# A change to a kernel

A Trainium2 kernel in Tile. Each change is traced through the code before it is run; then its result is given, and at the end why.

## The inputs

From the reference program:

~~~python
kernel_name = 'mk_conv_preact_d4_conv_nhwc128_35ac63'
~~~

The reference program's inputs, by name, type and shape:

~~~text
x: float32 [4, 56, 56, 128]
L0_conv_wq: float32 [128, 128]
L0_conv_bq: float32 [128]
L0_conv_wk: float32 [128, 128]
L0_conv_bk: float32 [128]
L0_conv_wv: float32 [128, 128]
L0_conv_bv: float32 [128]
L0_conv_wo: float32 [128, 128]
L0_conv_bo: float32 [128]
L0_conv_w1: float32 [128, 512]
L0_conv_b1: float32 [512]
L0_conv_w2: float32 [512, 128]
L0_conv_b2: float32 [128]
L0_conv_g1: float32 [128]
L0_conv_be1: float32 [128]
L0_conv_g2: float32 [128]
L0_conv_be2: float32 [128]
L1_conv_We: float32 [128, 256]
L1_conv_be: float32 [128]
L1_conv_Wn: float32 [128, 256]
L1_conv_bn: float32 [128]
L2_conv_wK: float32 [2, 1, 32, 16, 16, 2]
L2_conv_wKs: float32 [32, 1]
L2_conv_bKs: float32 [32]
L2_conv_wQ: float32 [2, 1, 32, 16, 16, 2]
L2_conv_wQs: float32 [32, 1]
L2_conv_bQs: float32 [32]
L2_conv_wV: float32 [2, 1, 32, 16, 16, 2]
L2_conv_wVs: float32 [32, 1]
L2_conv_bVs: float32 [32]
L2_conv_wP: float32 [2, 32, 1, 32, 32, 2]
L2_conv_wPs: float32 [1, 32]
L2_conv_bPs: float32 [1]
L2_conv_wM0: float32 [2, 1, 1, 32, 32, 2]
L2_conv_wM0s: float32 [1, 1]
L2_conv_bM0s: float32 [1]
L2_conv_wM1: float32 [2, 1, 1, 32, 32, 2]
L2_conv_wM1s: float32 [1, 1]
L2_conv_bM1s: float32 [1]
L2_conv_norm_g: float32 [6]
L2_conv_norm_b: float32 [6]
L3_conv_W: float32 [128, 128, 3, 1]
L3_conv_b: float32 [128]
~~~

## The kernel

This version passes the check below. Parts that the changes do not touch are left out, as marked.

~~~python
import math
from contextlib import ExitStack
import numpy as np
import concourse.bacc as bacc
import concourse.bass as bass
import concourse.tile as tile
from concourse import mybir
from concourse.bass_utils import run_bass_kernel_spmd
F32 = mybir.dt.float32
AF = mybir.ActivationFunctionType
ALU = mybir.AluOpType
AX = mybir.AxisListType
PSUM = bass.MemoryType.PSUM
DRAM = bass.MemoryType.DRAM
P = 128
B = 4
HH = 56
TOK = HH * HH
NB = 448
NBLK = TOK // NB
WIN = 49
NPAIR = TOK // (2 * WIN)
KC = 112
NKC = TOK // KC
HEADS = 32
def bc(ap, axis, n):
    ap = ap.unsqueeze(axis)
    shape = list(ap.shape)
    shape[axis] = n
    return ap.to_broadcast(shape)
def blk(j):
    return slice(j * NB, (j + 1) * NB)
class Env:
    pass
def host_constants():
    f = np.float32
    c = {}
    c["ident"] = np.eye(P, dtype=f)
# ... lines 39 to 50 left out
def make_consts(k, pool):
    nc = k.nc
    k.nident = pool.tile([P, P], F32, name="c_nident")
    nc.vector.tensor_scalar_mul(k.nident, k.ident, -1.0)
    k.ones = pool.tile([P, P], F32, name="c_ones")
    nc.vector.memset(k.ones, 1.0)
# ... lines 57 to 62 left out
def l0_host(i):
    f = np.float32
    w = {n: i["L0_conv_" + n] for n in ("wq", "wk", "wv", "wo", "w1")}
    for n in ("bq", "bk", "bv", "bo", "b2", "g1", "be1", "g2", "be2"):
# ... lines 67 to 69 left out
    for n in "qk":
        wt = np.zeros((P, 2, P), f)
        bt = np.zeros((P, 2), f)
        for p in range(2):
            for j in range(2):
                h = 2 * p + j
                wt[:, p, 64 * j:64 * j + 32] = i["L0_conv_w" + n][:, 32 * h:32 * h + 32]
# ... lines 77 to 80 left out
        w["w" + n + "2"] = wt
        w["b" + n + "2"] = bt
    return {"w0_" + n: v for n, v in w.items()}
def load_weights(k, pool, I, prefix, w=None, only=None, but=()):
    w = w or Env()
    for n, ap in I.items():
# ... lines 87 to 91 left out
def window_order(x):
    x = np.roll(x, (-3, -3), (1, 2)).reshape(B, 8, 7, 8, 7, P)
    return x.transpose(0, 5, 1, 3, 2, 4).reshape(B, P, TOK)
def group_norm_stats(k, pool, psum, xt, tag):
    nc = k.nc
    st = pool.tile([P, NBLK, 6], F32, tag=tag + "st", name="gn_st")
    for j in range(NBLK):
        nc.vector.bn_stats(st[:, j, :], xt[:, blk(j)])
    mv = pool.tile([P, 2], F32, tag=tag + "mv", name="gn_mv")
    nc.vector.bn_aggr(mv, st.rearrange("p a b -> p (a b)"))
    ps = psum.tile([P, 512], F32, tag="mm", name="gn_ps")
    nc.tensor.matmul(ps[:, 0:1], k.g4, mv[:, 0:1], start=True, stop=True)
    mr = pool.tile([P, 2], F32, tag=tag + "mr", name="gn_mr")
    nc.vector.tensor_copy(mr[:, 0:1], ps[:, 0:1])
    t = pool.tile([P, 1], F32, tag=tag + "t", name="gn_t")
    nc.vector.tensor_sub(t, mv[:, 0:1], mr[:, 0:1])
    nc.vector.tensor_mul(t, t, t)
    nc.vector.tensor_add(t, t, mv[:, 1:2])
    ps2 = psum.tile([P, 512], F32, tag="mm", name="gn_ps2")
    nc.tensor.matmul(ps2[:, 0:1], k.g4, t, start=True, stop=True)
    nc.scalar.activation(t, ps2[:, 0:1], AF.Sqrt, bias=k.eps)
    nc.vector.reciprocal(mr[:, 1:2], t)
    return mr
def apply_norm(k, out, xt, mr):
    k.nc.vector.tensor_scalar(out, xt, mr[:, 0:1], mr[:, 1:2], ALU.subtract, ALU.mult)
def layer_norm(k, pool, psum, src, dst, g, be):
    nc = k.nc
    for j0 in range(0, NBLK, 4):
        js = list(range(j0, min(j0 + 4, NBLK)))
        n = 32 * len(js)
        pv = psum.tile([P, 512], F32, tag="acc", name="ln_pv")
        for q, j in enumerate(js):
            pm = psum.tile([P, 512], F32, tag="mm", name="ln_pm")
            nc.tensor.matmul(pm[:, :NB], k.ones_c, src[:, blk(j)], start=True, stop=True)
            nc.vector.tensor_sub(dst[:, blk(j)], src[:, blk(j)], pm[:, :NB])
            sq = pool.tile([P, NB], F32, tag="sq", name="ln_sq", bufs=2)
            nc.scalar.activation(sq, dst[:, blk(j)], AF.Square)
            nc.tensor.matmul(pv[32 * q:32 * q + 32, :NB], k.ones_c[:, 0:32], sq, start=True, stop=True)
        r = pool.tile([P, NB], F32, tag="rs", name="ln_r", bufs=2)
        nc.scalar.activation(r[:n], pv[:n, :NB], AF.Sqrt, bias=k.eps[:n])
        nc.vector.reciprocal(r[:n], r[:n])
        for q, j in enumerate(js):
            pb = psum.tile([P, 512], F32, tag="mm", name="ln_pb")
            nc.tensor.matmul(pb[:, :NB], k.ones[32 * q:32 * q + 1, :], r[32 * q:32 * q + 1, :], start=True, stop=True)
            nc.vector.scalar_tensor_tensor(dst[:, blk(j)], dst[:, blk(j)], g, pb[:, :NB], ALU.mult, ALU.mult)
            nc.scalar.activation(dst[:, blk(j)], dst[:, blk(j)], AF.Identity, bias=be)
def evac(k, i, out, ps, bias):
    if i % 2:
        k.nc.scalar.activation(out, ps, AF.Identity, bias=bias)
    else:
        k.nc.vector.tensor_scalar_add(out, ps, bias)
def copy(k, i, out, ps):
    if i % 2:
        k.nc.scalar.copy(out, ps)
    else:
        k.nc.vector.tensor_copy(out, ps)
def window_attention(k, w, xw, xf):
    nc, tc = k.nc, k.tc
    scale = 1.0 / math.sqrt(32.0)
    with ExitStack() as es:
        big = es.enter_context(tc.tile_pool(name="w_big", bufs=1))
        wk = es.enter_context(tc.tile_pool(name="w_wk", bufs=2))
        ps_s = es.enter_context(tc.tile_pool(name="w_ps_s", bufs=1, space=PSUM))
        psum = es.enter_context(tc.tile_pool(name="w_ps", bufs=2, space=PSUM))
        mr = group_norm_stats(k, wk, psum, xw, "g")
        xg = big.tile([P, TOK], F32, name="w_xg")
        apply_norm(k, xg, xw, mr)
        qT = big.tile([P, TOK], F32, name="w_qT")
        kT = big.tile([P, TOK], F32, name="w_kT")
        for j in range(NBLK):
            for i, (dst, wt, bias) in enumerate(((qT, w.wq, w.bq), (kT, w.wk, w.bk))):
                pm = psum.tile([P, 512], F32, tag="mm", name="w_pm")
                nc.tensor.matmul(pm[:, :NB], wt, xg[:, blk(j)], start=True, stop=True)
                evac(k, i, dst[:, blk(j)], pm[:, :NB], bias)
        T2 = 2 * WIN
        v = big.tile([T2, NPAIR, P], F32, name="w_v")
        for p0 in range(0, NPAIR, 4):
            pm = psum.tile([P, 512], F32, tag="mm", name="w_pv")
            for i in range(4):
                nc.tensor.matmul(pm[:T2, i * P:(i + 1) * P], xg[:, (p0 + i) * T2:(p0 + i + 1) * T2], w.wv,
                                 start=True, stop=True)
            copy(k, p0 // 4, v[:, p0:p0 + 4, :].rearrange("p a c -> p (a c)"), pm[:T2, :])
        oT = big.tile([P, TOK], F32, name="w_oT")
        for p0 in range(0, NPAIR, 4):
            t0 = p0 * T2
            ss = ps_s.tile([T2, 4, 512], F32, name="w_ss")
            for i in range(4):
                ts = slice(t0 + i * T2, t0 + (i + 1) * T2)
                for h in range(4):
                    hs = slice(32 * h, 32 * h + 32)
                    nc.tensor.matmul(ss[:, h, i * T2:(i + 1) * T2], qT[hs, ts], kT[hs, ts], start=True, stop=True)
            sm = wk.tile([T2, 4, 4, T2], F32, name="w_sm")
            mask = bc(bc(k.wmask, 1, 4), 1, 4)
            nc.vector.tensor_add(sm, ss[:, :, :4 * T2].rearrange("p h (i t) -> p h i t", i=4), mask)
            smf = sm.rearrange("p h i t -> p (h i) t")
            red = wk.tile([T2, 16], F32, tag="red", name="w_max")
            nc.vector.tensor_reduce(red, smf, AX.X, ALU.max)
            nc.gpsimd.tensor_sub(smf, smf, bc(red, 2, T2))
            nc.scalar.activation(smf, smf, AF.Exp, scale=scale)
            den = wk.tile([T2, 16], F32, tag="den", name="w_den")
            nc.vector.tensor_reduce(den, smf, AX.X, ALU.add)
            nc.vector.reciprocal(den, den)
            nc.gpsimd.tensor_mul(smf, smf, bc(den, 2, T2))
            po = psum.tile([P, 512], F32, tag="mm", name="w_po")
            for i in range(4):
                pt = psum.tile([P, 4, P], F32, tag="acc", name="w_pt")
                for h in range(4):
                    nc.tensor.transpose(pt[:T2, h, :T2], sm[:, h, i, :], k.ident[:T2, :T2])
                pT = wk.tile([T2, 4, T2], F32, name="w_pT")
                copy(k, i, pT, pt[:T2, :, :T2])
                for h in range(4):
                    hs = slice(32 * h, 32 * h + 32)
                    nc.tensor.matmul(po[hs, i * T2:(i + 1) * T2], v[:, p0 + i, hs], pT[:, h, :], start=True, stop=True)
            evac(k, p0 // 4, oT[:, t0:t0 + 4 * T2], po[:, :4 * T2], w.bv)
        for j in range(NBLK):
# ... lines 207 to 212 stand in the diff
    with ExitStack() as es:
        big = es.enter_context(tc.tile_pool(name="a_big", bufs=1))
        wk = es.enter_context(tc.tile_pool(name="a_wk", bufs=3))
        psum = es.enter_context(tc.tile_pool(name="a_ps", bufs=2, space=PSUM))
        h1 = big.tile([P, TOK], F32, tag="h1", name="a_h1")
        layer_norm(k, wk, psum, xf, h1, w.g1, w.be1)
        qa = big.tile([P, 2, 2, TOK], F32, name="a_qa")
        ka = big.tile([P, 2, TOK], F32, name="a_ka")
        for i in range(2):
            nc.gpsimd.memset(qa[64 - 64 * i:128 - 64 * i, :, i, :], 0.0)
        for j in range(NBLK):
            for p in range(2):
                pm = psum.tile([P, 512], F32, tag="mm", name="a_pk")
                nc.tensor.matmul(pm[:, :NB], w.wk2[:, p, :], h1[:, blk(j)], start=True, stop=True)
                evac(k, 1, ka[:, p, blk(j)], pm[:, :NB], w.bk2[:, p:p + 1])
                pm = psum.tile([P, 512], F32, tag="mm", name="a_pq")
                nc.tensor.matmul(pm[:, :NB], w.wq2[:, p, :], h1[:, blk(j)], start=True, stop=True)
                for i in range(2):
                    o = slice(64 * i, 64 * i + 64)
                    evac(k, i, qa[o, p, i, blk(j)], pm[o, :NB], w.bq2[o, p:p + 1])
        va = big.tile([KC, NKC, 4, 64], F32, name="a_va")
        nc.gpsimd.memset(va[:, :, :, 32:64], 1.0)
        for c0 in range(0, NKC, 4):
            pm = psum.tile([P, 512], F32, tag="mm", name="a_pv")
            for i in range(4):
                nc.tensor.matmul(pm[:KC, i * P:(i + 1) * P], h1[:, (c0 + i) * KC:(c0 + i + 1) * KC], w.wv,
                                 start=True, stop=True)
            copy(k, c0 // 4, va[:, c0:c0 + 4, :, 0:32], pm[:KC, :].rearrange("p (i h d) -> p i h d", i=4, h=4))
        oT = big.tile([P, TOK], F32, tag="h1", name="a_oT")
        mx7 = big.tile([KC, NKC, 2, NBLK], F32, name="a_mx7")
        for p in range(2):
            rows = slice(0, 97)
            for c in range(NKC):
                cs = slice(c * KC, (c + 1) * KC)
                for j in range(NBLK):
                    for i in range(2):
                        pm = psum.tile([P, 512], F32, tag="mm", name="a_p1")
                        nc.tensor.matmul(pm[:KC, :NB], qa[rows, p, i, cs], ka[rows, p, blk(j)], start=True, stop=True)
                        nc.vector.tensor_reduce(mx7[:, c, i, j:j + 1], pm[:KC, :NB], AX.X, ALU.max)
            mx = wk.tile([KC, NKC, 2], F32, name="a_mx")
            nc.vector.tensor_reduce(mx, mx7, AX.X, ALU.max)
            for j in range(NBLK):
                for i in range(2):
                    r = 64 * i + 32
                    pm = psum.tile([P, 512], F32, tag="mm", name="a_pr")
# ... lines 258 to 260 left out
                    copy(k, i, qa[r:r + 1, p, i, blk(j)], pm[r:r + 1, :NB])
            for j in range(NBLK):
                po = psum.tile([P, 512], F32, tag="acc", name="a_po")
                for c in range(NKC):
                    cs = slice(c * KC, (c + 1) * KC)
                    ss = psum.tile([KC, 2, 512], F32, tag="ss", name="a_ss")
                    for i in range(2):
                        nc.tensor.matmul(ss[:, i, :NB], ka[rows, p, cs], qa[rows, p, i, blk(j)], start=True, stop=True)
                    pT = wk.tile([KC, 2, NB], F32, name="a_pT")
                    nc.scalar.activation(pT, ss[:, :, :NB], AF.Exp, scale=scale)
                    for i in range(2):
                        nc.tensor.matmul(po[64 * i:64 * i + 64, :NB], va[:, c, 2 * p + i, :], pT[:, i, :],
                                         start=(c == 0), stop=(c == NKC - 1))
                rec = wk.tile([P, NB], F32, tag="rec", name="a_rec", bufs=2)
                for i in range(2):
                    d = slice(64 * i + 32, 64 * i + 64)
                    nc.vector.reciprocal(rec[d], po[d, :NB])
                    o = slice(64 * p + 32 * i, 64 * p + 32 * i + 32)
                    nc.vector.tensor_mul(oT[o, blk(j)], po[64 * i:64 * i + 32, :NB], rec[d])
                    nc.scalar.activation(oT[o, blk(j)], oT[o, blk(j)], AF.Identity, bias=w.bv[o])
        for j in range(NBLK):
            pm = psum.tile([P, 512], F32, tag="mm", name="a_pf")
            nc.tensor.matmul(pm[:, :NB], w.wo, oT[:, blk(j)], start=True, stop=True)
            nc.vector.scalar_tensor_tensor(xf[:, blk(j)], pm[:, :NB], w.bo, xf[:, blk(j)], ALU.add, ALU.add)
RING = 28
def fast_attention(k, w, xf):
    nc, tc = k.nc, k.tc
    scale = 1.0 / math.sqrt(32.0)
    heads = [slice(32 * h, 32 * h + 32) for h in range(4)]
    half = (slice(0, 64), slice(64, 128))
    with ExitStack() as es:
        big = es.enter_context(tc.tile_pool(name="f_big", bufs=1))
        qT = big.tile([P, TOK], F32, name="f_qT")
        kT = big.tile([P, TOK], F32, name="f_kT")
        va = big.tile([P, 25, P], F32, name="f_va")
        ring = big.tile([P, RING, NB], F32, name="f_ring")
        h1 = ring[:, 0:NBLK, :].rearrange("p a n -> p (a n)")
        with tc.tile_pool(name="f_ln", bufs=2) as lk, tc.tile_pool(name="f_ps0", bufs=2, space=PSUM) as psum:
            layer_norm(k, lk, psum, xf, h1, w.g1, w.be1)
            for j in range(NBLK):
                for i, (dst, wt, bias) in enumerate(((qT, w.wq, w.bq), (kT, w.wk, w.bk))):
                    pm = psum.tile([P, 512], F32, tag="mm", name="f_pq")
                    nc.tensor.matmul(pm[:, :NB], wt, h1[:, blk(j)], start=True, stop=True)
                    evac(k, i, dst[:, blk(j)], pm[:, :NB], bias)
            for c0 in range(0, 25, 4):
                pm = psum.tile([P, 512], F32, tag="mm", name="f_pv")
                n = min(4, 25 - c0)
                for i in range(n):
                    c = c0 + i
                    for o in half if c == 24 else (slice(0, P),):
                        nc.tensor.matmul(pm[o, i * P:(i + 1) * P], h1[:, c * P:min(c * P + P, TOK)], w.wv,
                                         start=True, stop=True)
                copy(k, c0 // 4, va[:, c0:c0 + n, :].rearrange("p a c -> p (a c)"), pm[:, :n * P])
        wk = es.enter_context(tc.tile_pool(name="f_wk", bufs=2))
        ps = es.enter_context(tc.tile_pool(name="f_ps", bufs=1, space=PSUM))
        oT = big.tile([P, TOK], F32, name="f_oT")
# ... lines 317 to 323 left out
        def sums(j, c, acc):
            e, a = (nc.gpsimd, "p") if c % 3 == 0 else (nc.vector, "d")
            before = acc.get(a)
            if before is None:
                acc[a] = slots(j, c)
                return
            acc[a] = acc.setdefault(a + "sum", wk.tile([P, 4, NB], F32, tag="acc" + a, name="f_acc" + a)
                                    if a + "sum" not in acc else None)
            e.tensor_add(acc[a], before, slots(j, c))
        def values(j, c, po, p24):
            for h in range(4):
                o = half[h % 2] if c == 24 else slice(0, P)
                p = p24[o, h // 2, :] if c == 24 else slots(j, c)[:, h, :]
                nc.tensor.matmul(po[heads[h], :NB], va[o, c, heads[h]], p, start=(c == 0), stop=(c == 24))
        def finish(j, raw, acc, p24, pd):
            for a in "dp":
                for h in range(4):
                    nc.tensor.matmul(pd[heads[h], 0, :NB], k.ones[:, 0:32], acc[a][:, h, :], start=(a == "d"), stop=False)
            for h in range(4):
                o = half[h % 2]
                nc.tensor.matmul(pd[heads[h], 0, :NB], k.ones[o, 0:32], p24[o, h // 2, :], start=False, stop=True)
            den = wk.tile([P, NB], F32, name="f_den")
            nc.vector.tensor_copy(den, pd[:, 0, :NB])
            nc.vector.reciprocal(den, den)
            nc.vector.tensor_mul(oT[:, blk(j)], raw, den)
# ... lines 349 to 356 left out
        with tc.manual_schedule(engines={mybir.EngineType.PE}):
            for j in range(NBLK):
                po = ps.tile([P, 512], F32, tag="po", name="f_po")
                raw = wk.tile([P, NB], F32, name="f_raw")
                acc, t, done = {}, 0, 0
                while t < 96:
                    turn, slot = n % 2, (96 * j + t) % RING
                    m = min((4, 3)[turn], RING - slot, 96 - t)
                    ss = bank(turn)
                    for i in range(m):
                        c, h = divmod(t + i, 4)
                        nc.tensor.matmul(ss[:, i, :NB], kT[heads[h], c * P:(c + 1) * P], qT[heads[h], blk(j)],
                                         start=True, stop=True)
                    nc.scalar.activation(ring[:, slot:slot + m, :], ss[:, :m, :NB], AF.Exp, scale=scale)
                    t += m
                    while 4 * (done + 1) <= t:
                        sums(j, done, acc)
                        late.append((n + 2, values, j, done, po, None))
                        done += 1
                    n += 1
                    flush()
                ss = bank(n % 2)
                for h in range(4):
                    nc.tensor.matmul(ss[half[h % 2], h // 2, :NB], kT[heads[h], 24 * P:TOK], qT[heads[h], blk(j)],
                                     start=True, stop=True)
                p24 = wk.tile([P, 2, NB], F32, name="f_p24")
                nc.scalar.activation(p24, ss[:, 0:2, :NB], AF.Exp, scale=scale)
                late.append((n + 2, values, j, 24, po, p24))
                late.append((n + 2, nc.vector.tensor_copy, raw, po[:, :NB]))
                late.append((n + 5, finish, j, raw, acc, p24))
                n += 1
                flush()
            flush(True)
        for j in range(NBLK):
            pm = ps.tile([P, 512], F32, tag="po", name="f_pf")
            nc.tensor.matmul(pm[:, :NB], w.wo, oT[:, blk(j)], start=True, stop=True)
            nc.vector.scalar_tensor_tensor(xf[:, blk(j)], pm[:, :NB], w.bvo, xf[:, blk(j)], ALU.add, ALU.add)
def attention_bias(k, w, pool):
    with k.tc.tile_pool(name="b_ps", bufs=1, space=PSUM) as psum:
        w.bvo = pool.tile([P, 1], F32, name="w_bvo")
# ... lines 397 to 428 stand in the diff
    N = 8 * WIN
    with ExitStack() as es:
        big = es.enter_context(tc.tile_pool(name="m_big", bufs=1))
        wk = es.enter_context(tc.tile_pool(name="m_wk", bufs=2))
        psum = es.enter_context(tc.tile_pool(name="m_ps", bufs=2, space=PSUM))
        y = big.tile([P, TOK], F32, name="m_y")
        layer_norm(k, wk, psum, xf, y, w.g2, w.be2)
        for wi in range(8):
            ts = slice(wi * N, (wi + 1) * N)
            hT = wk.tile([P, 4, N], F32, name="m_hT")
            for f in range(4):
                ph = psum.tile([P, 512], F32, tag="mm", name="m_ph")
                nc.tensor.matmul(ph[:, :N], w.w1[:, f * P:(f + 1) * P], y[:, ts], start=True, stop=True)
                nc.scalar.activation(hT[:, f, :], ph[:, :N], AF.Gelu, bias=w.b1[:, f:f + 1])
            po = psum.tile([P, 512], F32, tag="acc", name="m_po")
            for f in range(4):
                nc.tensor.matmul(po[:, :N], w.w2[:, f, :], hT[:, f, :], start=(f == 0), stop=(f == 3))
            nc.vector.scalar_tensor_tensor(xf[:, ts], po[:, :N], w.b2, xf[:, ts], ALU.add, ALU.add)
            a = xf[:, ts].rearrange("p (w i j) -> p w i j", w=8, i=7)
            x = xw[:, ts].rearrange("p (w i j) -> p w i j", w=8, i=7)
            for i0, i1 in (((0, 7),) if wi < 7 else ((0, 4), (4, 7))):
                r0 = (7 * wi + 3 + i0) % HH
                rows = x1[:, r0:r0 + i1 - i0, :]
                nc.gpsimd.tensor_add(
                    rows[:, :, 3:52].rearrange("p i (w j) -> p w i j", w=7), a[:, 0:7, i0:i1, :], x[:, 0:7, i0:i1, :])
                nc.gpsimd.tensor_add(rows[:, :, 52:56], a[:, 7, i0:i1, 0:4], x[:, 7, i0:i1, 0:4])
                nc.gpsimd.tensor_add(rows[:, :, 0:3], a[:, 7, i0:i1, 4:7], x[:, 7, i0:i1, 4:7])
EDGE_TURNS = "ddpddpdpddpddp"
def edge_layer(k, w, x1):
    nc, tc = k.nc, k.tc
    xf = x1.rearrange("p l n -> p (l n)")
    nd = 4 * EDGE_TURNS.count("d")
    quarters = [slice(32 * q, 32 * q + 32) for q in range(4)]
    with ExitStack() as es:
        big = es.enter_context(tc.tile_pool(name="e_big", bufs=1))
        wk = es.enter_context(tc.tile_pool(name="e_wk", bufs=2))
        psum = es.enter_context(tc.tile_pool(name="e_ps", bufs=2, space=PSUM))
        mr = group_norm_stats(k, wk, psum, xf, "g")
        xg = big.tile([P, TOK], F32, name="e_xg")
        apply_norm(k, xg, xf, mr)
        for j in range(NBLK):
            pa = psum.tile([P, 512], F32, tag="pa", name="e_pa")
            nc.tensor.matmul(pa[:, :NB], w.W1, xg[:, blk(j)], start=True, stop=True)
            a = wk.tile([P, NB], F32, name="e_a")
            nc.scalar.copy(a, pa[:, :NB])
            pc = psum.tile([P, 512], F32, tag="mm", name="e_pc")
            nc.tensor.matmul(pc[:, :NB], w.W2, xg[:, blk(j)], start=True, stop=True)
            c = wk.tile([P, 8, HH], F32, name="e_c")
            nc.vector.tensor_scalar(c.rearrange("p l m -> p (l m)"), pc[:, :NB], w.be, -1.0, ALU.add, ALU.mult)
            rest = wk.tile([P, 8], F32, name="e_rest")
            nc.vector.tensor_reduce(rest, c[:, :, 0:nd], AX.X, ALU.add)
            nc.vector.tensor_scalar_mul(rest, rest, -1.0)
            acc = psum.tile([P, 4, 512], F32, name="e_acc", bufs=1)
            at = {"d": 0, "p": nd}
            for g, e in enumerate(EDGE_TURNS):
                t = wk.tile([P, 4, 8, HH], F32, tag="e_" + e, name="e_t" + e, bufs=4 if e == "d" else 3)
                cm = bc(c[:, :, at[e]:at[e] + 4].rearrange("p l m -> p m l"), 3, HH)
                at[e] += 4
                if e == "d":
                    am = bc(pa[:, :NB].rearrange("p (l n) -> p l n", l=8), 1, 4)
                    nc.vector.tensor_tensor(t, am, cm, ALU.max)
                else:
                    nc.gpsimd.tensor_sub(t, bc(a.rearrange("p (l n) -> p l n", l=8), 1, 4), cm)
                    tf = t.rearrange("p m l n -> p (m l n)")
                    nc.scalar.activation(tf, tf, AF.Relu)
                for q in range(4):
                    for r, o in enumerate(quarters):
                        nc.tensor.matmul(acc[quarters[q], r, :NB], k.ident[o, o],
# ... lines 497 to 499 left out
            nc.scalar.copy(sums, acc[:, :, :NB])
            po = psum.tile([P, 512], F32, tag="mm", name="e_po")
            nc.tensor.matmul(po[:, :NB], w.Wn[:, 0, :], xg[:, blk(j)], start=True, stop=False)
            nc.tensor.matmul(po[:, :NB].rearrange("p (l n) -> p l n", l=8), w.Wn[:, 1, :], bc(rest, 2, HH),
                             start=False, stop=False)
            for r in range(4):
                nc.tensor.matmul(po[:, :NB], w.Wnq[:, r, :], sums[:, r, :], start=False, stop=(r == 3))
            o = wk.tile([P, NB], F32, name="e_o")
            nc.scalar.activation(o, po[:, :NB], AF.Relu, bias=w.bn)
            nc.vector.tensor_add(xf[:, blk(j)], xf[:, blk(j)], o)
# ... lines 510 to 524 left out
def l2_constants():
# ... lines 526 to 530 left out
    def fh(freqs, scale):
# ... lines 532 to 535 left out
        return np.stack([np.stack(x, 1), np.stack(ix, 1)], 1) * scale
    def pad(m):
        return np.concatenate([m, np.zeros(m.shape[:-1] + (64 - m.shape[-1],))], -1)
    s = math.sqrt(ND) / NPIX
# ... lines 540 to 545 left out
    c["fs"] = np.stack([pad(fh(RS, s)), pad(fh(RS, s * math.sqrt(2)))], 1)
    fr = [pad(fh(RR, v))[:, 0] for v in (s * math.sqrt(2), s)]
# ... lines 548 to 556 left out
    for ri in range(2):
        for n, r in enumerate(RS):
# ... lines 559 to 563 left out
    for ri in range(2):
        for n, r in enumerate((12, 13, 40, 41)):
# ... lines 566 to 570 left out
def l2_host(i):
# ... lines 572 to 579 left out
    for x, n in enumerate("QK"):
        v = g["w" + n][:, 0]
        v = np.concatenate([v[0][:, :12], v[1]], 1).transpose(1, 3, 2, 0)
        for j, r in enumerate(RS):
# ... lines 584 to 598 left out
    for x, rows in enumerate((at, other)):
# ... lines 600 to 631 left out
    for n in ("M0", "M1"):
        m = rows(g["w" + n][:, :, 0])[0].transpose(0, 2, 1).copy()
# ... lines 634 to 638 left out
def image_norm(k, pool, psum, src, dst, gain, keep=None):
    nc = k.nc
    s = pool.tile([P, HH], F32, tag="in_s", name="in_s")
    nc.vector.tensor_reduce(s, src, AX.X, ALU.add)
    pm = psum.tile([P, 512], F32, tag="mm", name="in_pm")
    nc.tensor.matmul(pm[:, :HH], k.ones_px, s, start=True, stop=True)
    nc.vector.tensor_sub(dst, src, bc(pm[:, :HH], 2, HH))
    sq = pool.tile([P, HH, HH], F32, tag="in_sq", name="in_sq", bufs=1)
# ... lines 647 to 649 left out
    pv = psum.tile([P, 512], F32, tag="mm", name="in_pv")
# ... lines 651 to 664 left out
        ps = psum.tile([P, 512], F32, tag="mm", name="rd_ps")
# ... lines 666 to 672 left out
def spectra(k, w, st, x2d, xad):
# ... lines 674 to 676 left out
    with ExitStack() as es:
        big = es.enter_context(tc.tile_pool(name="s_big", bufs=1))
        wk = es.enter_context(tc.tile_pool(name="s_wk", bufs=2))
        psum = es.enter_context(tc.tile_pool(name="s_ps", bufs=3, space=PSUM))
        for b in range(B):
            x2 = wk.tile([P, HH, HH], F32, name="s_x2")
            nc.sync.dma_start(x2, x2d[b])
            mr = group_norm_stats(k, wk, psum, x2.rearrange("p t h -> p (t h)"), "g")
# ... lines 685 to 696 left out
                    ps = psum.tile([P, 512], F32, tag="acc", name="s_ps")
# ... lines 698 to 708 left out
                ps = psum.tile([P, 512], F32, tag="acc", name="s_px")
# ... lines 710 to 718 left out
        wk = es.enter_context(tc.tile_pool(name="d_wk", bufs=1))
# ... lines 720 to 762 left out
def attention_weights(k, I, w, st):
    nc, tc = k.nc, k.tc
    with ExitStack() as es:
        big = es.enter_context(tc.tile_pool(name="q_big", bufs=1))
        wk = es.enter_context(tc.tile_pool(name="q_wk", bufs=2))
# ... lines 768 to 785 left out
        with tc.tile_pool(name="q_ps0", bufs=2, space=PSUM) as psum:
# ... lines 787 to 795 left out
        with tc.tile_pool(name="q_ps", bufs=1, space=PSUM) as psum:
            for bp in range(2):
# ... lines 798 to 801 left out
                acc = psum.tile([P, 4, 512], F32, name="q_acc")
                def add(u, x, rows, b2, start=False, stop=False):
# ... lines 804 to 838 left out
        with tc.tile_pool(name="q_ps1", bufs=2, space=PSUM) as psum:
            at = st.AT.rearrange("p (i f) b t -> p b i f t", f=2)
            for b in range(B):
                for i0 in range(0, 8, 4):
                    pt = psum.tile([P, 4, P], F32, name="q_pt")
# ... lines 844 to 859 left out
def attend(k, st, dd):
    nc, tc = k.nc, k.tc
    with ExitStack() as es:
        dk = es.enter_context(tc.tile_pool(name="u_dk", bufs=3))
        wk = es.enter_context(tc.tile_pool(name="u_wk", bufs=2))
        psum = es.enter_context(tc.tile_pool(name="u_ps", bufs=2, space=PSUM))
        for g in range(4):
            cs = slice(8 * g, 8 * g + 8)
            for n in (1, 2, 0):
# ... lines 869 to 875 left out
                for bp in range(2):
# ... lines 877 to 885 left out
                    po = psum.tile([P, 512], F32, tag="acc", name="u_po")
# ... lines 887 to 910 left out
def attended_rows(k, st, yd):
    nc, tc = k.nc, k.tc
    with tc.tile_pool(name="r_wk", bufs=2) as wk, tc.tile_pool(name="r_ps", bufs=4, space=PSUM) as psum:
        for bp in range(2):
            yr = wk.tile([112, 2, 32, HH], F32, name="r_y")
            for c0 in range(0, 32, 4):
                pt = psum.tile([P, 4, P], F32, name="r_pt")
# ... lines 918 to 922 left out
def mix_weights(k, st, pool):
# ... lines 924 to 926 left out
    with tc.tile_pool(name="x_wk", bufs=1) as wk, tc.tile_pool(name="x_ps", bufs=1, space=PSUM) as psum:
# ... lines 928 to 934 left out
        pm = psum.tile([1, B, HH], F32, name="x_pm")
# ... lines 936 to 961 left out
def sample_output(k, w, st, b, pools, x2d, xad, yd, out):
    nc = k.nc
    big, wk, psum = pools
# ... lines 965 to 967 left out
        return psum.tile([P, 512], F32, tag=tag, name="o_" + tag)
    def factor(var, gain, name):
        r = wk.tile([P, HH], F32, tag=name, name="o_" + name)
        nc.scalar.activation(r, var, AF.Sqrt, bias=k.eps)
# ... lines 972 to 974 left out
    def squares(ps, j, n, t):
        sq = wk.tile([P, NB], F32, tag="sq", name="o_sq")
        p = t.shape[0]
        nc.scalar.activation(sq[:p].rearrange("p (a b) -> p a b", a=t.shape[1]), t, AF.Square)
        nc.tensor.matmul(ps[:, :NB], (k.ones_px if n == NBLK else k.ones)[:p, :], sq[:p], start=(j == 0), stop=(j == n - 1))
    def variance(ps, inner):
        var = wk.tile([P, HH], F32, tag="var", name="o_var")
        s = ps[:, :NB].rearrange("p (t h) -> p t h", t=HH) if inner else ps[:, :NB].rearrange("p (c t) -> p t c", t=HH)
        nc.vector.tensor_reduce(var, s, AX.X, ALU.add)
# ... lines 984 to 991 left out
    def spectrum(src):
        z = big.tile([HH, 2, 32, HH], F32, tag="z", name="o_z")
        for i, t0 in enumerate(range(0, HH, 8)):
# ... lines 995 to 998 left out
            copy(k, 0 if i % 3 == 2 else 1, z.rearrange("p r c t -> p (r c) t")[:, :, t0:t0 + 8],
                 ps[:HH].rearrange("p (t f) -> p f t", t=8))
        return z
    def weighted(z, m, dc=None):
        y = big.tile([112, 32, HH], F32, tag="y", name="o_y", bufs=3)
        pq = bank("st")
        for c0 in range(0, 32, 8):
            ts = []
            for x in range(2):
# ... lines 1008 to 1012 left out
                nc.vector.tensor_mul(t, ps[:112, :NB].rearrange("p (c t) -> p c t", c=8), bc(m[:, x, c0:c0 + 8], 2, HH))
# ... lines 1014 to 1019 left out
    def image_blocks(y):
        for j in range(NBLK):
            v = wk.tile([64, NB], F32, tag="v", name="o_v")
            nc.scalar.copy(v, image_rows(y, 8 * j, 8))
# ... lines 1024 to 1027 left out
    nc.sync.dma_start(x, x2d[b])
# ... lines 1029 to 1038 left out
    for j in range(NBLK):
        nc.scalar.copy(flat(v)[:, blk(j)], image_rows(y, 8 * j, 8))
# ... lines 1041 to 1043 left out
    for j in range(NBLK):
        hs = slice(8 * j, 8 * j + 8)
# ... lines 1046 to 1051 left out
        squares(pq, j, NBLK, att[:, :, hs])
# ... lines 1053 to 1068 left out
    nc.vector.tensor_mul(t1, att, bc(fs, 2, HH))
# ... lines 1070 to 1075 left out
    nc.vector.tensor_mul(y, y, bc(f3[:112], 1, 32))
    nc.gpsimd.tensor_mul(att, att, bc(f1, 2, HH))
# ... lines 1078 to 1080 left out
    for j, pw in image_blocks(y):
        nc.vector.tensor_add(flat(t1)[:, blk(j)], flat(t1)[:, blk(j)], pw)
        nc.scalar.activation(flat(g)[:, blk(j)], flat(t1)[:, blk(j)], AF.Gelu, bias=w.bg)
# ... lines 1084 to 1092 left out
    nc.vector.tensor_mul(y, y, bc(f4[:112], 1, 32))
# ... lines 1094 to 1096 left out
    for j, pw in image_blocks(y):
        nc.vector.scalar_tensor_tensor(flat(t1)[:, blk(j)], flat(g)[:, blk(j)], w.ms[:, 2:3], pw, ALU.mult, ALU.add)
        sq = wk.tile([P, NB], F32, tag="sq", name="o_sq2")
        nc.scalar.activation(sq, flat(t1)[:, blk(j)], AF.Square)
        nc.vector.tensor_reduce(s2[:, 8 * j:8 * j + 8], sq.rearrange("p (t h) -> p t h", t=8), AX.X, ALU.add)
# ... lines 1102 to 1107 left out
    gs = wk.tile([P, NBLK, 6], F32, tag="gs", name="o_gs")
    for j in range(NBLK):
        tj = t1[:, 8 * j:8 * j + 8, :]
        nc.vector.tensor_mul(tj, tj, bc(f5[:, 8 * j:8 * j + 8], 2, HH))
        nc.vector.scalar_tensor_tensor(flat(x)[:, blk(j)], flat(t1)[:, blk(j)], w.bo, flat(x)[:, blk(j)], ALU.add, ALU.add)
        nc.vector.bn_stats(gs[:, j, :], flat(x)[:, blk(j)])
    yield
    mr = group_norm_factors(k, wk, bank, gs)
# ... lines 1116 to 1118 left out
    apply_norm(k, n, x, mr)
    nl = wk.tile([P, HH + 2], F32, tag="nl", name="o_nl")
    nc.vector.tensor_reduce(nl, a, AX.X, ALU.add)
    pn = bank("st")
    for j in range(NBLK):
        nc.tensor.matmul(pn[:, :NB], k.ident, flat(n)[:, blk(j)], start=(j == 0), stop=(j == NBLK - 1))
    na = wk.tile([P, 3, HH], F32, tag="na", name="o_na")
    nc.vector.tensor_reduce(na[:, 1, :], pn[:, :NB].rearrange("p (l a) -> p a l", l=8), AX.X, ALU.add)
    nc.vector.tensor_sub(na[:, 0, :], na[:, 1, :], n[:, HH - 1, :])
    nc.vector.tensor_sub(na[:, 2, :], na[:, 1, :], n[:, 0, :])
    ps = bank("z")
# ... lines 1130 to 1137 left out
    nc.gpsimd.tensor_add(o, bc(s12[:, 0, :], 2, HH), bc(s12[:, 1, :], 1, HH))
    yield
    for j in range(NBLK):
# ... lines 1141 to 1144 left out
        nc.tensor.matmul(pw[:, :NB], k.ident, flat(o)[:, blk(j)], start=False, stop=True)
# ... lines 1146 to 1152 left out
def group_norm_factors(k, pool, bank, st):
# ... lines 1154 to 1156 left out
    ps = bank("st")
    nc.tensor.matmul(ps[:, 0:1], k.g4, mv[:, 0:1], start=True, stop=True)
    mr = pool.tile([P, 2], F32, tag="mr", name="gf_mr")
    nc.vector.tensor_copy(mr[:, 0:1], ps[:, 0:1])
    t = pool.tile([P, 1], F32, tag="gt", name="gf_t")
    nc.vector.tensor_sub(t, mv[:, 0:1], mr[:, 0:1])
    nc.vector.tensor_mul(t, t, t)
    nc.vector.tensor_add(t, t, mv[:, 1:2])
    ps = bank("st")
    nc.tensor.matmul(ps[:, 0:1], k.g4, t, start=True, stop=True)
    nc.scalar.activation(t, ps[:, 0:1], AF.Sqrt, bias=k.eps)
    nc.vector.reciprocal(mr[:, 1:2], t)
    return mr
def outputs(k, w, st, x2d, xad, yd, out):
    tc = k.tc
    with ExitStack() as es:
        pools = [es.enter_context(tc.tile_pool(name=n, bufs=2)) for n in ("o_big", "o_wk")]
        pools.append(es.enter_context(tc.tile_pool(name="o_ps", bufs=2, space=PSUM)))
        samples = [sample_output(k, w, st, b, pools, x2d, xad, yd, out) for b in range(B)]
        turn, live = 0, []
        while samples or live:
            if samples and turn % 10 == 0:
                live.append(samples.pop(0))
            live = [g for g in live if next(g, 0) is None]
            turn += 1
def l3_host(i):
    return {"w3_W": i["L3_conv_W"][:, :, :, 0].transpose(1, 2, 0), "w3_b": i["L3_conv_b"].reshape(P, 1)}
def build(k, C, I, out):
    nc, tc = k.nc, k.tc
    with ExitStack() as es:
        cp = es.enter_context(tc.tile_pool(name="const", bufs=1))
        dp = es.enter_context(tc.tile_pool(name="dram", bufs=1, space=DRAM))
        load_consts(k, cp, {n: C[n] for n in ("ident", "g4", "wmask")})
        make_consts(k, cp)
        x2d = dp.tile([B, P, HH, HH], F32, name="x2d")
        xad = dp.tile([B, P, HH, HH], F32, name="xad")
        yd = dp.tile([B, 112, 32, HH], F32, name="yd")
        dd = dp.tile([3, 4, 2, 16, NB], F32, name="dd")
        with tc.tile_pool(name="w01", bufs=1) as wp, tc.tile_pool(name="io", bufs=1) as io:
# ... lines 1196 to 1206 stand in the diff
                edge_layer(k, w1, x1)
# ... lines 1208 to 1217 stand in the diff
        w2 = load_weights(k, l2p, I, "w2_", but=("V", "Vrev", "P", "qk", "qkr", "qk4", "eye"))
        load_weights(k, l2p, I, "w3_", w2)
        st = Env()
        st.norm = l2p.tile([P, B, 2, HH], F32, name="norm")
        st.AbT = l2p.tile([HH, B, HH], F32, name="AbT")
        value_weights(k, I, w2, dd)
        with tc.tile_pool(name="xh", bufs=1) as xp:
            st.xh = xp.tile([112, B, 2, 32, HH], F32, name="xh")
            st.AT = xp.tile([112, 16, B, 64], F32, name="AT")
            with tc.tile_pool(name="sp", bufs=1) as sp:
                st.S = sp.tile([P, 2, 16, 64], F32, name="S")
                st.iS = sp.tile([P, 2, 16, 64], F32, name="iS")
                st.R = sp.tile([P, 2, 17, 64], F32, name="R")
                st.apart = dp.tile([8, 16, B, 64], F32, name="apart")
                spectra(k, w2, st, x2d, xad)
                attention_weights(k, I, w2, st)
            ys = ExitStack()
            rp = ys.enter_context(tc.tile_pool(name="y", bufs=1, side="right"))
            st.y = rp.tile([P, 2, 32, 2, HH], F32, name="y")
            attend(k, st, dd)
        attended_rows(k, st, yd)
        ys.close()
        mix_weights(k, st, l2p)
        conv_weights(k, w2, l2p)
        outputs(k, w2, st, x2d, xad, yd, out)
def kernel(**inputs):
    i = {n: np.asarray(v) for n, v in inputs.items()}
    arrays = {"in_x": window_order(i["x"])}
    for host in (l0_host, l1_host, l2_host, l3_host):
        arrays.update({"in_" + n: v for n, v in host(i).items()})
    arrays.update({"const_" + n: v for n, v in {**host_constants(), **l2_constants()}.items()})
    arrays = {n: np.ascontiguousarray(v) for n, v in arrays.items()}
    nc = bacc.Bacc("TRN2", target_bir_lowering=False, num_devices=1)
    aps = {n: nc.dram_tensor(n, a.shape, mybir.dt.from_np(a.dtype), kind="ExternalInput").ap() for n, a in arrays.items()}
    out = nc.dram_tensor("out", (B, P, HH, HH), F32, kind="ExternalOutput").ap()
    with tile.TileContext(nc) as tc:
        k = Env()
        k.nc, k.tc = nc, tc
# ... lines 1256 to 1259 left out
~~~

## The check

Each version is built for the chip and then run in the instruction-level simulator with its race detector on. The run must end, and the outputs must be finite and agree with the reference within bounds. A version can fail by a data race, a semaphore race, a deadlock, NaN or inf, wrong values, a read of memory that it has not written, or a refusal by the build. The simulator fills memory that was never written with NaN and refuses most reads of bytes that still belong to an earlier tile. Tile gives a tile its slot at its first write; tiles of one tag take their slots in the order in which the code first writes them, while other ready work may be reordered; a deadlock over slots is found when the kernel is built.

## Change 1, to the kernel above

~~~diff
--- before.py
+++ after.py
@@ -207,6 +207,78 @@
             pm = psum.tile([P, 512], F32, tag="mm", name="w_pf")
             nc.tensor.matmul(pm[:, :NB], w.wo, oT[:, blk(j)], start=True, stop=True)
             evac(k, j, xf[:, blk(j)], pm[:, :NB], w.bo)
+PAIRS = 6
+UNIT = 3
+def fast_windows(k, w, xw, xf, mr):
+    nc, tc = k.nc, k.tc
+    scale = 1.0 / math.sqrt(32.0)
+    heads = [slice(32 * h, 32 * h + 32) for h in range(4)]
+    T2 = 2 * WIN
+    with ExitStack() as es:
+        big = es.enter_context(tc.tile_pool(name="w_big", bufs=1))
+        wk = es.enter_context(tc.tile_pool(name="w_wk", bufs=2))
+        ps_s = es.enter_context(tc.tile_pool(name="w_ps_s", bufs=1, space=PSUM))
+        psum = es.enter_context(tc.tile_pool(name="w_ps", bufs=2, space=PSUM))
+        xg = big.tile([P, TOK + 16], F32, name="w_xg")
+        qT = big.tile([P, TOK], F32, name="w_qT")
+        kT = big.tile([P, TOK + 16], F32, name="w_kT")
+        v = big.tile([P, NPAIR, 4, 33], F32, name="w_v")
+        for t in (xg, kT):
+            nc.gpsimd.memset(t[:, TOK:], 0.0)
+        nc.gpsimd.memset(v[:, :, :, 32:33], 1.0)
+        for j in range(NBLK):
+            apply_norm(k, xg[:, blk(j)], xw[:, blk(j)], mr)
+            for i, (dst, wt, bias) in enumerate(((qT, w.wq, w.bq), (kT, w.wk, w.bk))):
+                pm = psum.tile([P, 512], F32, tag="mm", name="w_pm")
+                nc.tensor.matmul(pm[:, :NB], wt, xg[:, blk(j)], start=True, stop=True)
+                evac(k, 1, dst[:, blk(j)], pm[:, :NB], bias)
+        for p0 in range(0, NPAIR, 4):
+            pm = psum.tile([P, 512], F32, tag="mm", name="w_pv")
+            for i in range(4):
+                for par in range(2):
+                    t = (p0 + i) * T2 + par * WIN
+                    nc.tensor.matmul(pm[64 * par:64 * par + 64, i * P:(i + 1) * P], xg[:, t:t + 64], w.wv,
+                                     start=True, stop=True)
+            nc.vector.tensor_copy(v[:, p0:p0 + 4, :, 0:32], pm.rearrange("p (a h d) -> p a h d", a=4, h=4))
+        o = big.tile([P, NPAIR, P], F32, name="w_o")
+        oT = big.tile([P, TOK], F32, name="w_oT")
+        for p0 in range(0, NPAIR, PAIRS):
+            m = min(PAIRS, NPAIR - p0)
+            ss = ps_s.tile([P, 4, 512], F32, name="w_ss")
+            for i in range(m):
+                for h in range(4):
+                    for par in range(2):
+                        t = (p0 + i) * T2 + par * WIN
+                        nc.tensor.matmul(ss[64 * par:64 * par + 64, h, i * WIN:(i + 1) * WIN], kT[heads[h], t:t + 64],
+                                         qT[heads[h], t:t + WIN], start=True, stop=True)
+            pT = wk.tile([P, 4, PAIRS * WIN + 16], F32, name="w_pT")
+            nc.gpsimd.memset(pT[:, :, m * WIN:m * WIN + 16], 1.0)
+            nc.scalar.activation(pT[:, :, :m * WIN], ss[:, :, :m * WIN], AF.Exp, scale=scale)
+            for i0 in range(0, m, UNIT):
+                n = min(UNIT, m - i0)
+                po = psum.tile([P, 512], F32, tag="acc", name="w_po")
+                for i in range(n):
+                    for h in range(4):
+                        for par in range(2):
+                            r = slice(64 * par, 64 * par + WIN)
+                            c = (4 * i + h) * 33
+                            nc.tensor.matmul(po[64 * par:64 * par + 64, c:c + 33], pT[r, h, (i0 + i) * WIN:(i0 + i) * WIN + 64],
+                                             v[r, p0 + i0 + i, h, :], start=True, stop=True)
+                p4 = po[:, :n * 132].rearrange("p (a h d) -> p a h d", a=n, h=4)
+                rec = wk.tile([P, UNIT, 4], F32, name="w_rec")
+                nc.vector.reciprocal(rec[:, :n], p4[:, :, :, 32])
+                nc.vector.tensor_mul(o[:, p0 + i0:p0 + i0 + n, :].rearrange("p a (h d) -> p a h d", h=4), p4[:, :, :, 0:32],
+                                     bc(rec[:, :n], 3, 32))
+        for p0 in range(0, NPAIR, 4):
+            pt = psum.tile([P, 4, P], F32, tag="mm", name="w_pt")
+            for i in range(4):
+                nc.tensor.transpose(pt[:, i, :], o[:, p0 + i, :], k.ident)
+            copy(k, p0 // 4, oT[:, p0 * T2:(p0 + 4) * T2].rearrange("p (a b t) -> p a b t", a=4, b=2),
+                 pt.rearrange("p a (b t) -> p a b t", b=2)[:, :, :, :WIN])
+        for j in range(NBLK):
+            pm = psum.tile([P, 512], F32, tag="mm", name="w_pf")
+            nc.tensor.matmul(pm[:, :NB], w.wo, oT[:, blk(j)], start=True, stop=True)
+            evac(k, j, xf[:, blk(j)], pm[:, :NB], w.bvo)
 def global_attention(k, w, xf):
     nc, tc = k.nc, k.tc
     scale = 1.0 / math.sqrt(32.0)
@@ -397,32 +469,63 @@
         ps = psum.tile([P, 512], F32, name="b_p")
         k.nc.tensor.matmul(ps[:, 0:1], w.wo, w.bv, start=True, stop=True)
         k.nc.vector.tensor_add(w.bvo, ps[:, 0:1], w.bo)
+def input_norms(k, I, pool):
+    nc, tc = k.nc, k.tc
+    k.mr = pool.tile([P, B, 2], F32, name="mr0")
+    k.longest = pool.tile([1, 1], F32, name="longest")
+    with tc.tile_pool(name="i_wk", bufs=2) as wk, tc.tile_pool(name="i_ps", bufs=2, space=PSUM) as psum:
+        pl = psum.tile([112, B, 28], F32, name="i_pl", bufs=1)
+        for b in range(B):
+            x = wk.tile([P, TOK], F32, name="i_x", bufs=3)
+            nc.sync.dma_start(x, I["x"][b])
+            mr = group_norm_stats(k, wk, psum, x, "g")
+            nc.vector.tensor_copy(k.mr[:, b, :], mr)
+            nc.vector.tensor_mul(mr[:, 0:1], mr[:, 0:1], mr[:, 1:2])
+            nc.vector.tensor_scalar_mul(mr[:, 0:1], mr[:, 0:1], -1.0)
+            nc.scalar.activation(x, x, AF.Square, bias=mr[:, 0:1], scale=mr[:, 1:2])
+            for c in range(28):
+                nc.tensor.matmul(pl[:, b, c:c + 1], x[:, 112 * c:112 * c + 112], k.ones[:, 0:1], start=True, stop=True)
+        top = wk.tile([112, 1], F32, name="i_top")
+        nc.vector.tensor_reduce(top, pl.rearrange("p b c -> p (b c)"), AX.X, ALU.max)
+        pt = psum.tile([P, 512], F32, tag="mm", name="i_pt")
+        nc.tensor.matmul(pt[0:1, :112], top, k.ident[:112, :112], start=True, stop=True)
+        nc.vector.tensor_reduce(k.longest, pt[0:1, :112], AX.X, ALU.max)
 def scores_are_small(k, w, pool, limit=64.0):
     nc, tc = k.nc, k.tc
     with tc.tile_pool(name="z_wk", bufs=2) as wk, tc.tile_pool(name="z_ps", bufs=1, space=PSUM) as psum:
-        length = wk.tile([1, 2, 4], F32, name="z_len", bufs=1)
-        for i, (wt, bias) in enumerate(((w.wq, w.bq), (w.wk, w.bk))):
-            sq = wk.tile([P, P], F32, name="z_sq")
-            nc.vector.tensor_scalar_mul(sq, wt, w.g1)
-            nc.vector.tensor_mul(sq, sq, sq)
-            ps = psum.tile([1, 2, P], F32, name="z_p")
-            nc.tensor.matmul(ps[:, 0, :], k.ones[:, 0:1], sq, start=True, stop=True)
-            ps2 = psum.tile([1, P], F32, name="z_p2")
-            nc.tensor.matmul(ps2, w.be1, wt, start=True, stop=False)
-            nc.tensor.matmul(ps2, bias, k.ident, start=False, stop=True)
-            both = wk.tile([1, 2, P], F32, name="z_both")
-            nc.scalar.activation(both[:, 0, :], ps[:, 0, :], AF.Copy, scale=float(P))
-            nc.scalar.activation(both[:, 1, :], ps2, AF.Square)
-            norm = wk.tile([1, 2, 4], F32, name="z_norm")
-            nc.vector.tensor_reduce(norm, both.rearrange("p a (h d) -> p a h d", h=4), AX.X, ALU.add)
-            nc.scalar.activation(norm, norm, AF.Sqrt)
-            nc.vector.tensor_add(length[:, i, :], norm[:, 0, :], norm[:, 1, :])
-        top = wk.tile([1, 4], F32, name="z_top")
-        nc.vector.tensor_mul(top, length[:, 0, :], length[:, 1, :])
-        most = wk.tile([1, 1], F32, name="z_most")
-        nc.vector.tensor_reduce(most, top, AX.X, ALU.max)
+        most = wk.tile([1, 2], F32, name="z_most", bufs=1)
+        for layer in range(2):
+            length = wk.tile([1, 2, 4], F32, name="z_len")
+            for i, (wt, bias) in enumerate(((w.wq, w.bq), (w.wk, w.bk))):
+                sq = wk.tile([P, P], F32, name="z_sq")
+                if layer:
+                    nc.vector.tensor_scalar_mul(sq, wt, w.g1)
+                    nc.vector.tensor_mul(sq, sq, sq)
+                else:
+                    nc.vector.tensor_mul(sq, wt, wt)
+                ps = psum.tile([1, 2, P], F32, name="z_p")
+                nc.tensor.matmul(ps[:, 0, :], k.ones[:, 0:1], sq, start=True, stop=True)
+                ps2 = psum.tile([1, P], F32, name="z_p2")
+                if layer:
+                    nc.tensor.matmul(ps2, w.be1, wt, start=True, stop=False)
+                nc.tensor.matmul(ps2, bias, k.ident, start=not layer, stop=True)
+                both = wk.tile([1, 2, P], F32, name="z_both")
+                if layer:
+                    nc.scalar.activation(both[:, 0, :], ps[:, 0, :], AF.Copy, scale=float(P))
+                else:
+                    nc.vector.tensor_scalar_mul(both[:, 0, :], ps[:, 0, :], k.longest)
+                nc.scalar.activation(both[:, 1, :], ps2, AF.Square)
+                norm = wk.tile([1, 2, 4], F32, name="z_norm")
+                nc.vector.tensor_reduce(norm, both.rearrange("p a (h d) -> p a h d", h=4), AX.X, ALU.add)
+                nc.scalar.activation(norm, norm, AF.Sqrt)
+                nc.vector.tensor_add(length[:, i, :], norm[:, 0, :], norm[:, 1, :])
+            top = wk.tile([1, 4], F32, name="z_top")
+            nc.vector.tensor_mul(top, length[:, 0, :], length[:, 1, :])
+            nc.vector.tensor_reduce(most[:, layer:layer + 1], top, AX.X, ALU.max)
+        top = wk.tile([1, 1], F32, name="z_top1")
+        nc.vector.tensor_reduce(top, most, AX.X, ALU.max)
         k.small = pool.tile([1, 1], mybir.dt.int32, name="z_small")
-        nc.vector.tensor_scalar(k.small, most, limit * math.sqrt(32.0), None, ALU.is_lt)
+        nc.vector.tensor_scalar(k.small, top, limit * math.sqrt(32.0), None, ALU.is_lt)
         return nc.values_load(k.small[0:1, 0:1], min_val=0, max_val=1)
 def mlp(k, w, xf, xw, x1):
     nc, tc = k.nc, k.tc
@@ -1196,11 +1299,12 @@
             w0 = load_weights(k, wp, I, "w0_")
             w1 = load_weights(k, wp, I, "w1_")
             attention_bias(k, w0, wp)
-            def first_layers(attention, x, to):
+            input_norms(k, I, wp)
+            def first_layers(windows, attention, x, to):
                 xw = io.tile([P, TOK], F32, name="xw")
                 nc.sync.dma_start(xw, x)
                 xf = io.tile([P, TOK], F32, name="xf")
-                window_attention(k, w0, xw, xf)
+                windows(k, w0, xw, xf)
                 attention(k, w0, xf)
                 x1 = io.tile([P, HH, HH], F32, name="x1")
                 mlp(k, w0, xf, xw, x1)
@@ -1208,10 +1312,10 @@
                 nc.sync.dma_start(to, x1)
             with tc.If(scores_are_small(k, w0, wp) > 0) as small:
                 for b in range(B):
-                    first_layers(fast_attention, I["x"][b], x2d[b])
+                    first_layers(lambda *a: fast_windows(*a, k.mr[:, b, :]), fast_attention, I["x"][b], x2d[b])
             with small.Else():
                 with tc.For_i(0, B, 1) as b:
-                    first_layers(global_attention, I["x"][bass.ds(b, 1)].rearrange("b p t -> (b p) t"),
+                    first_layers(window_attention, global_attention, I["x"][bass.ds(b, 1)].rearrange("b p t -> (b p) t"),
                                  x2d[bass.ds(b, 1)].rearrange("b p l n -> (b p) l n"))
         l2p = es.enter_context(tc.tile_pool(name="l2", bufs=1))
         load_consts(k, l2p, {n: C[n] for n in C if n not in ("ident", "g4", "wmask")})
~~~

### Trace

**Step 1. The hunks.**
- `fast_windows` is added. SBUF tiles: `xg`, `kT` `[P,3152]`, `qT`, `oT` `[P,3136]`, `v` `[P,32,4,33]`, `o` `[P,32,128]`, `pT` `[P,4,310]`, `rec`. PSUM: `w_ss` and tags "mm", "acc".
- `input_norms` is added: `k.mr`, `k.longest`, `i_x`, `i_pl`, `i_top`, tag "mm".
- `scores_are_small` gains a two-trip `layer` loop; `z_most` becomes `[1,2]`, `z_len` takes two slots.
- `build` calls `input_norms`; `first_layers` takes `windows`; If uses a lambda, Else uses `window_attention`.

**Step 2. PSUM space.** `w_ss` is `[P,4,512]` F32, 4 banks at `bufs=1`. "mm" and "acc" take 2 banks each; `w_pt` `[P,4,P]` is 2048 bytes, one bank. The total is 8 of 8. No other PSUM pool is open. `input_norms` needs 2 + 1.

**Step 3. SBUF space.** `w_big`: 12608·2 + 12544·2 + 16896 + 16384 = 83584 bytes. `w_wk`: 2·(4960 + 48) = 10016 before padding. About 94 KB. `fast_attention` holds 50176 for the ring, 25088 for q and k, 12800, 12544, and about 43000 in `f_wk`, some 143 KB beside the same outer pools. The new function is well below that peak. The growth of `w01` is 32 + 4 bytes before padding; the total cannot be formed from printed lines. `i_x` takes 37632 bytes while the `io` pool has no big tile or, at most, its three; that stays below the same peak.

**Step 4. Does `t:t+64` leave the tensor or meet unwritten bytes?** The last t is 31·98 + 49 = 3087, ending at 3151. `xg` and `kT` are 3152 wide and `nc.gpsimd.memset(t[:, TOK:], 0.0)` fills 3136..3151. The query slice ends at 3136. First trip: t = 0 and 49, keys 0..63 and 49..112, all written by blocks.

**Step 5. V.** The matmul writes `pm[0:64]` and `pm[64:128]`, four column groups of 128, so all 512 columns of all partitions are written before `tensor_copy`. The copy fills d 0..31 and the memset fills d 32. Columns a, h, d match w.wv's channel order 32h+d. Rows 49..63 hold the next window's tokens, but `r = slice(64 * par, 64 * par + WIN)` leaves them out of the contraction.

**Step 6. Scores.** Stationary `[32,64]`, moving `[32,49]`, output `[64,49]` in bank h. With m = 6 columns reach 294; with the last group (p0 = 30) m = 2, columns 0..97. Could different row tiles collide? Bank h is only ever written from row tile 32h, so two row tiles never share a bank inside `w_ss`. Every partition and column that the Exp reads has been written.

**Step 7. The tail of `pT`.** The stationary slice is `(i0+i)*49 : +64`. At m = 6, i0+i = 5 it is 245..308; the memset covers 294..309. In a middle group, i0+i = 2 reads 98..161, all from Exp. At m = 2 the last slice is 49..112 and the memset covers 98..113. No unwritten column is read. The extra output rows 49..63 are finite: they combine positive weights, so their denominators are positive.

**Step 8. Values.** Row tile 0 writes partitions 0..63 and row tile 64 writes 64..127 of one bank. The Trainium skill, on PSUM, reports the measured error for two row tiles in one bank × quadrant; it also quotes a vendor sentence that bars different row tiles from the same bank. Is this pair caught? Here the quadrants are always disjoint. The passing code's score chunk 24 writes `ss[half[h % 2], h // 2]` from row tiles 32h, also in disjoint halves of a bank; that supports the quadrant reading but does not prove it. Some risk remains. Columns end at 11·33 + 33 = 396. Every matmul is a closed `start=True, stop=True`, so cleared bits lose nothing.

**Step 9. Division and layout.** `p4` with n = 3 is 396 columns, with n = 2 it is 264; d = 33. `rec[:, :n]` is `[P,n,4]`, the same as `p4[:, :, :, 32]`. `tensor_mul` has one PSUM input and one SBUF input, with at most three free dimensions. `o` is filled for pairs 0..2, 3..5, up to 30..31, all partitions. The transpose puts channel on the partition and 64·par + token on the free axis; `[:, :, :, :WIN]` picks 49 of each 64, and `oT` splits 392 into 4·2·49. The order matches.

**Step 10. Result meaning.** The softmax denominator comes from the ones column. Value bias: weights sum to one, so adding wo·bv + bo through `w.bvo` at the end equals adding `w.bv` before wo; `attention_bias(k, w0, wp)` writes `bvo` first. Keys are confined to one window, which `wmask` presumably enforced; its contents are left out. It was one mask shared by all pairs, so nothing window-specific is lost.

**Step 11. `input_norms`.** `k.mr[:, b, :]` is copied before `mr` is altered; Tile orders the later write. Then mr0 = −mean·rstd, and Square(x·rstd − mean·rstd) is the squared normalised value. 28 slices of 112 cover 3136; sums over channels give `[112,1]` each. `i_pl` is 448 bytes per partition, every column written by four samples before the reduce. `top` is the stationary operand `[112,1]` against a 112 identity, giving `[1,112]`. `k.longest` is the greatest squared length. Scale and bias as `[P,1]` pointers are forms that the ACTIVATE description in the Trainium skill's ScalarE page allows.

**Step 12. The gate.** Layer 0: `start=not layer` is True on the only matmul into `ps2`; layer 1 starts with the `be1` product and accumulates. Layer 0's first part is longest·Σw², a valid Cauchy–Schwarz bound, and it covers cross-window keys too. `most` columns 0 and 1 are both written before the final reduce. `z_len` is live within one trip. If the bound is not small, the old path runs, so either branch gives correct numbers.

**Step 13. Binding and slots.** The lambda is called inside its own trip, so `b` is that trip's value, and the arguments fill `(k, w, xw, xf, mr)`. `ss` with one slot waits on Exp, which needs only a `pT` slot; `pT` is freed by value matmuls that need only "acc" slots, freed by VectorE. No cycle appears.

**Step 14. Weighing.** No fault was traced. The riskiest access is the 64-column stationary slice of `pT`, closed by `nc.gpsimd.memset(pT[:, :, m * WIN:m * WIN + 16], 1.0)`; next comes the two-row-tile bank of step 8, closed by disjoint quadrants. The forecast is that the version passes.

Verdict before the run: it passes the check (chance of passing: 87 in 100).

### Result

The version passed the check.

## Why change 1 passed

A near version produced NaN or inf:

~~~text
NonfiniteError: w_rec_736 has 3840 nonfinite elements, 7.8125%
~~~

From that version to this one:

~~~diff
--- before.py
+++ after.py
@@ -253,5 +253,5 @@
                                          qT[heads[h], t:t + WIN], start=True, stop=True)
             pT = wk.tile([P, 4, PAIRS * WIN + 16], F32, name="w_pT")
-            nc.gpsimd.memset(pT[:, :, m * WIN:m * WIN + 16], 0.0)
+            nc.gpsimd.memset(pT[:, :, m * WIN:m * WIN + 16], 1.0)
             nc.scalar.activation(pT[:, :, :m * WIN], ss[:, :, :m * WIN], AF.Exp, scale=scale)
             for i0 in range(0, m, UNIT):
~~~

The place most easily broken is the spare part of the stationary slice `pT[r, h, (i0 + i) * WIN:(i0 + i) * WIN + 64]`. Each query window has 49 columns, so output rows 49..63 and 113..127 come from the 15 columns after it. For most pairs those are the next pair's `Exp` values, which are positive. For the last pair of a group they are columns 294..308 (98..112 when m is 2), which only the `memset` writes.

With 0.0 there, those rows' products with the ones column of `v` are 0, and `nc.vector.reciprocal(rec[:, :n], p4[:, :, :, 32])` gives inf. The near version's message counts this: 30 rows × 4 heads = 120 of the 128 × 3 × 4 = 1536 values, or 7.8125%. The printed 3840 is 120 × 32, the view widened by `bc(rec[:, :n], 3, 32)`.

With 1.0 each such denominator is 49 and everything stays finite. The deciding rule is the check's own finiteness rule, seen in the message, applied to arithmetic in the code. The copy after the transpose keeps only `:WIN` of each 64 columns, so the spare values never reach `oT`. What a chip's transpose would do with inf or NaN in `o` was not run.

The trace in hindsight. The forecast was right. Step 7 decided it: it followed the slice 245..308 into the `memset` columns 294..309 and noted that the spare rows' "denominators are positive", which is exactly what the near version lacks. The recount of its columns, of the PSUM banks and of the printed tile bytes agrees. Step 10 guessed at what `wmask` enforced, and step 3 had no complete outer total; the pass settles both only for this build and simulator. The doubt of step 8, two row tiles in disjoint quadrants of one bank, drew no complaint from the simulator; on a chip this pattern was not run.

To carry over. When a matmul slice is widened past the useful columns and its result is later divided, check that the padding gives a non-zero denominator in the spare rows, for the last pair of a full and of a short group. Being written is not enough.
